# A change to a kernel

A Trainium2 kernel in raw Bass. Each change is traced through the code before it is run; then its result is given, and at the end why.

## The inputs

From the reference program:

~~~python
kernel_name = 'mk_recurrent_d1_jaxref_r8_96dd47'
~~~

The reference program's inputs, by name, type and shape:

~~~text
L0_attn_x: float32 [4, 256, 256]
L0_attn_ln1_w: float32 [256]
L0_attn_in_proj_w: float32 [4256, 256]
L0_attn_conv_w: float32 [2176, 1, 4]
L0_attn_conv_b: float32 [2176]
L0_attn_A_log: float32 [32]
L0_attn_D_param: float32 [32]
L0_attn_dt_bias: float32 [32]
L0_attn_mnorm_w: float32 [2048]
L0_attn_out_proj_w: float32 [256, 2048]
L0_attn_ln2_w: float32 [256]
L0_attn_mlp_in_w: float32 [2048, 256]
L0_attn_mlp_out_w: float32 [256, 1024]
L0_ffn_gate_w: float32 [8, 256]
L0_ffn_shared_wg: float32 [352, 256]
L0_ffn_shared_wu: float32 [352, 256]
L0_ffn_shared_wd: float32 [256, 352]
L0_ffn_exp_wg: float32 [8, 176, 256]
L0_ffn_exp_wu: float32 [8, 176, 256]
L0_ffn_exp_wd: float32 [8, 256, 176]
~~~

## The kernel

This version passes the check below. Parts that the changes do not touch are left out, as marked.

~~~python
from contextlib import ExitStack
import concourse.bass as bass
from concourse import mybir
from concourse.alu_op_type import AluOpType as ALU
ACT = mybir.ActivationFunctionType
F32 = mybir.dt.float32
F32R = mybir.dt.float32r
BF16 = mybir.dt.bfloat16
U32 = mybir.dt.uint32
AX_X = mybir.AxisListType.X
P = 128
BATCH, SEQ, HID = 4, 256, 256
TOK = BATCH * SEQ
TT = TOK // P
KH = HID // P
HEADS, HD, NST, TAPS = 32, 64, 64, 4
DIN = HEADS * HD
XCH = DIN + 2 * NST
CT = DIN // P
PAIRS = CT // 2
# ... lines 21 to 25 left out
FFP = FT * P
ROUTED_SCALE = 2.5
EPS = 1e-5
SPLIT = 3
NR = NE + 1
# ... lines 31 to 44 stand in the diff
ORDER = (0, 1, 2, 3, PAIRS, 4, 5, 6, 7)
def place(unit):
    return ORDER.index(unit)
def units_at(i, last):
    if i < 2:
        return [PAIRS - 2 + i]
    if last or i >= PAIRS:
        return []
    return ([PAIRS] if i == PAIRS - 2 else []) + [i - 2]
def convolved_at(i, last):
    return [PAIRS - 3] if i == 0 else units_at(i - 1, last)
def in_step(i, lag, prev):
# ... lines 57 to 63 stand in the diff
        if i < PAIRS:
            keys += [("xtr", i), ("z", i)]
# ... lines 66 to 72 stand in the diff
        if last and i == ROUTE_STEP:
            keys += [("gate", 0), ("gate", 1)]
        if last and i == ROUTE_STEP + 1:
            keys.append(("prob", 0))
        if last and i == COMB_STEP:
            keys += [("comb", 0), ("comb", 1)]
# ... lines 79 to 89 stand in the diff
MLP_ITEMS = MOE_ITEMS[:4]
EARLY = (("gate", 0), ("gate", 1), ("up", 0))
class Banks:
    def __init__(self):
        self.base = [0] * 8
    def phase(self, items, times=1, carried=None):
        base, seen, table = list(self.base), [0] * 8, {}
        for key, bank in items:
            table[key] = (bank, base[bank], seen[bank])
            seen[bank] += 1
        self.base = [b + times * n for b, n in zip(self.base, seen)]
        if carried is not None:
            key, bank = carried
            table[key] = (bank, base[bank], -1)
        return {k: (bank, b0, seen[bank], n) for k, (bank, b0, n) in table.items()}
# ... lines 105 to 112 stand in the diff
IN_LAST = BANKS.phase(sequence_items(True, True), 1, CARRIED)
IN_MOE = BANKS.phase(MOE_ITEMS, FT)
IN_MOE_ACC = BANKS.phase([(("acc", n), ACC + n) for n in range(4)])
IN_X1T = BANKS.phase([(("x1t", n), n) for n in range(4)])
IN_MLP = BANKS.phase(MLP_ITEMS, MT)
IN_MLP_ACC = BANKS.phase([(("acc", n), ACC + n) for n in range(4)])
def fills(table, key, it=0):
    bank, base, per, n = table[key]
    return bank, it * per + (base + n)
# ... lines 122 to 135 stand in the diff
A_LN = A_EXP + 1
# ... lines 137 to 142 stand in the diff
R_COMB = 2 + 2 * TT + 4 + 7
R_PART = R_COMB + 1
R_SPLIT = R_PART + 1
RA_HI, RA_MID = 1, 3
def build(nc, x, wx, wz, wo, wgu, wd, pack_a_in, pack_b_in, eye_in, sel_head_in, sel_exp_in, out):
    with ExitStack() as ctx:
        def sb(name, shape, dt=F32):
            return ctx.enter_context(nc.sbuf_tensor(name, shape, dt))
        def sem(name):
            return ctx.enter_context(nc.semaphore(name))
        wx_r = sb("wx_r", [P, 2, KH * XCH], F32R)
        wz_r = sb("wz_r", [P, 2, KH * DIN], F32R)
        wo_r = sb("wo_r", [P, 2, CT * HID], F32R)
        xrT = sb("xrT", [P, 2, KH, TOK], F32R)
        g_r = sb("g_r", [P, 2, 2, 512], F32R)
        wdt_r = sb("wdt_r", [P, 2, KH, P], F32R)
# ... lines 159 to 169 left out
        pack_a = sb("pack_a", [P, sum(n for _, n in PACK_A)])
        pack_b = sb("pack_b", [P, sum(n for _, n in PACK_B)])
# ... lines 172 to 176 left out
                col += n
        ident, ln1_sb, cb = small["ident"], small["ln1"], small["conv_b"]
        cw = small["conv_w"].rearrange("p (j s) -> p j s", s=TAPS)
        wdt_sb = small["wdt"].rearrange("p (k n) -> p k n", k=KH)
        wgate_sb = small["wgate"].rearrange("p (k n) -> p k n", k=KH)
# ... lines 182 to 188 stand in the diff
        st = sb("st", [P, 6, TT])
        xn_all = sb("xn_all", [P, TT, HID])
# ... lines 191 to 197 stand in the diff
        xsT_v = xsT[:, :].rearrange("p (j t) -> p j t", j=CT)
        bT = sb("bT", [NST, SEQ])
        cT = sb("cT", [NST, SEQ])
        acc = sb("acc", [P, 2, 2, SEQ])
        acc_bc = sb("acc_bc", [P, 1, SEQ])
        gsq = sb("gsq", [P, 512])
        s_sb = sb("s_sb", [P, SEQ + P])
        var_g = sb("var_g", [P, 2])
        rstd_g = sb("rstd_g", [P, 2])
# ... lines 207 to 217 stand in the diff
        hraw = arena[:, 6144:7168].rearrange("p (r n) -> p r n", r=2)
        sg = arena[:, 7168:8192].rearrange("p (r n) -> p r n", r=2)
        ssq_x1 = sb("ssq_x1", [P, TT])
        var_x1 = sb("var_x1", [P, TT])
        rstd_x1 = sb("rstd_x1", [P, TT])
        raw = [arena[:, SLOT * n:SLOT * n + SLOT] for n in range(4)]
        v, q_, neg, e, u, lnu, d, c_, f, dtT, dec, part = (
            arena[:, 4 * SLOT + SEQ * n:4 * SLOT + SEQ * (n + 1)] for n in range(12))
# ... lines 226 to 230 left out
        junk = xsT[:, 0:2048].rearrange("p (t n) -> p t n", t=TT)
        wgate_all = wgate_sb.unsqueeze(2).to_broadcast([P, KH, P // NE, NE])
        _, score, top, mask0, mask1, wsc, topf = (rk[:, 64 * n:64 * n + 64].rearrange("p (t e) -> p t e", t=TT)
                                                     for n in range(7))
        topi = rk[:, 448:512].bitcast(U32).rearrange("p (t e) -> p t e", t=TT)
# ... lines 236 to 255 left out
        v_step, a_step, p_step = sem("v_step"), sem("a_step"), sem("p_step")
# ... lines 257 to 267 left out
        def await_full(eng, table, key, it=0):
# ... lines 269 to 271 left out
        def await_free(eng, table, key, it=0):
            b, n = fills(table, key, it)
            if not (isinstance(n, int) and n == 0):
                eng.wait_ge(bank_free[b], n)
            return bank[b]
        def await_read(eng, table, key, it=0):
            b, n = fills(table, key, it)
            eng.wait_ge(bank_free[b], n + 1)
        def is_full(ins, table, key):
            ins.then_inc(bank_full[table[key][0]], 1)
        def is_free(ins, table, key):
            ins.then_inc(bank_free[table[key][0]], 1)
        def reached(eng, name, n):
            eng.wait_ge(S[name], n + CREDIT)
# ... lines 286 to 308 left out
        def at(b, n, size):
            return slice(b * n, b * n + size) if isinstance(b, int) else bass.ds(b * n, size)
# ... lines 311 to 315 left out
        def _(sp):
            sp.dma_start(xn_all[:, 0:2, :], x[:, 0:2, :]).then_inc(loaded_x[0], 16)
# ... lines 318 to 325 left out
            sp.dma_start(xn_all[:, 2:TT, :], x[:, 2:TT, :]).then_inc(loaded_x[1], 16)
# ... lines 327 to 331 left out
            for dst, src in ((pack_b, pack_b_in), (eye, eye_in), (sel_head, sel_head_in)):
                sp.dma_start(dst[:], src).then_inc(loaded_small[1], 16)
# ... lines 334 to 340 left out
            for q in range(BATCH):
                if q < 2:
                    reached(sp, "xs_ready", BATCH * UNITS)
                else:
                    await_read(sp, IN_LAST, ("xn", q - 2))
                sp.dma_start(acc[:, q % 2, :, :], x[:, 2 * q:2 * q + 2, :]).then_inc(loaded_xq[q % 2], 16)
            def weights(m, r):
                reached(sp, "gu_split", m - 1)
                sp.dma_start(raw_gu[:, r, :], wgu[at(m, P, P), :]).then_inc(loaded_gu[r], 16)
                reached(sp, "d_split", m - 1)
                sp.dma_start(raw_d[:, r, :], wd[at(m, P, P), :]).then_inc(loaded_d[r], 16)
# ... lines 352 to 358 left out
            await_read(sp, IN_LAST, ("op", 0))
# ... lines 360 to 378 left out
        def split_chunk(eng, n):
# ... lines 380 to 382 left out
            if w == 1:
                dst, hi = (wz_v[:, s, :, 512 * c:512 * c + 512] for s in (1, 0))
                src = src.rearrange("p (k n) -> p k n", k=KH)
            else:
                dst, hi = (wo_r[:, s, 1024 * c:1024 * c + 1024] for s in (1, 0))
            eng.tensor_tensor(dst, src, hi.bitcast(F32), ALU.subtract).then_inc(S["wzo_split"], 1)
        @block.vector
        def _(dve):
            steps = [0]
            def step(ins):
                steps[0] += 1
                ins.then_inc(v_step, 1)
                dve.wait_ge(v_step, steps[0])
            def many(made):
                for ins in made:
                    steps[0] += 1
                    ins.then_inc(v_step, 1)
                dve.wait_ge(v_step, steps[0])
# ... lines 401 to 405 left out
            step(dve.memset(comb_split[:], 0.0))
            def centre(g):
                a, b = LN_GROUPS[g]
                dve.wait_ge(loaded_x[g], 16)
                step(dve.reduce_sum(st[:, 0, a:b], xn_all[:, a:b, :], AX_X))
                step(dve.tensor_scalar(st[:, 1, a:b], st[:, 0, a:b], 1.0 / HID, None, ALU.mult))
                many([dve.tensor_scalar(xn_all[:, t, :], xn_all[:, t, :], st[:, 1, t:t + 1], None, ALU.subtract)
                      for t in range(a, b)])
                assert steps[0] == V_CENTRED[g], steps
            def norm_xr(g):
                a, b = LN_GROUPS[g]
                dve.wait_ge(p_step, P_RSTD * (g + 1))
# ... lines 418 to 426 stand in the diff
                for k in range(KH):
                    toks = slice(SEQ * q, SEQ * q + SEQ)
                    ins = dve.scalar_tensor_tensor(xrT[:, 1, k, toks], pb[:, 256 * k:256 * k + 256], ln1_sb[:, k:k + 1],
                                                   xrT[:, 0, k, toks].bitcast(F32), ALU.mult, ALU.subtract)
                is_free(ins, IN_SETUP, ("xr", q))
            def convolve(unit, table, it, turn, name="xp"):
                key = (name, unit)
                pb = await_full(dve, table, key, it)
                n = place(unit)
                reached(dve, "tap_ready", turn * UNITS + n + 1)
                n_tiles = 2 if unit < PAIRS else 1
                at0 = turn * CONV + n * 4 - (2 if n > place(PAIRS) else 0)
                for s in range(1, TAPS):
                    for jj in range(n_tiles):
                        if s > 1:
                            reached(dve, "conv_step", at0 + (s - 2) * n_tiles + jj + 1)
                        a = conv_place(unit)[:, jj, s:SEQ]
                        ins = dve.scalar_tensor_tensor(a, pb[:, jj * SEQ:jj * SEQ + SEQ - s],
                                                       cw[:, 2 * unit + jj, TAPS - 1 - s:TAPS - s], a, ALU.mult, ALU.add)
                        if s < TAPS - 1:
                            ins.then_inc(S["conv_step"], 1)
                is_free(ins, table, key)
            centre(0)
            centre(1)
# ... lines 451 to 457 stand in the diff
            convolve(ORDER[1], IN_FIRST, 0, 0)
            norm_xr(1)
            convolve(ORDER[2], IN_FIRST, 0, 0)
            for q in range(1, BATCH):
                split_xr(q)
# ... lines 463 to 469 stand in the diff
                rows = slice(HEADS * b, HEADS * b + HEADS)
                made.append(dve.tensor_scalar(v[rows, :], pb[rows, (b % 2) * SEQ:(b % 2) * SEQ + SEQ], dt_bias[rows, :], None,
                                              ALU.add))
            many(made)
            for n in range(2):
# ... lines 475 to 481 stand in the diff
            many([dve.tensor_scalar(d, u, -1.0, None, ALU.add), dve.tensor_scalar(f, e, -1.0, 1.0, ALU.mult, ALU.add),
                  dve.tensor_scalar(q_, v, 0.0, None, ALU.max)])
            step(dve.tensor_tensor(c_, e, d, ALU.subtract))
            step(dve.tensor_tensor(c_, c_, f, ALU.mult))
            dve.wait_ge(a_step, A_LN)
            step(dve.tensor_tensor(c_, c_, lnu, ALU.add))
            step(dve.tensor_tensor(dtT, q_, c_, ALU.add))
            assert steps[0] == V_DT
            convolve(ORDER[4], IN_FIRST, 0, 0)
            dve.wait_ge(a_step, A_DEC)
            step(dve.memset(dec[:, 0:1], 0.0))
            assert steps[0] == V_RESET
            dve.wait_ge(a_step, A_HI)
            step(dve.tensor_tensor(part, dec, hi, ALU.subtract))
            assert steps[0] == V_PART
            def by_head(s, whole):
                return [dve.tensor_copy(decay0[HEADS * s:HEADS * s + HEADS, SEQ * b:SEQ * b + SEQ],
                                        whole[HEADS * b:HEADS * b + HEADS, :]) for b in range(BATCH)]
            many(by_head(0, hi))
# ... lines 501 to 511 stand in the diff
                for ins in made:
                    r_steps[0] += 1
                    ins.then_inc(r_step, 1)
                dve.wait_ge(r_step, r_steps[0])
            def variance(key, table, it):
                pb = await_full(dve, table, key, it)
                ins = dve.tensor_scalar(var_g[:], pb[:, 0:2], 1.0 / DIN, EPS, ALU.mult, ALU.add)
                is_free(ins, table, key)
# ... lines 520 to 525 stand in the diff
                                                   ALU.mult, ALU.add)
# ... lines 527 to 548 stand in the diff
                    if last:
                        for q in XN_AT.get(i, ()):
                            dve.wait_ge(loaded_xq[q % 2], 16 * (q // 2 + 1))
                            for t in range(2):
                                tt = 2 * q + t
                                ins = dve.tensor_scalar(acc[:, q % 2, t, :], acc[:, q % 2, t, :], st[:, 1, tt:tt + 1],
                                                        st[:, 4, tt:tt + 1], ALU.subtract, ALU.mult)
                            ins.then_inc(S["xq_normed"], 1)
                    if i == 3 and prev:
                        residual(("op", -1), b - 1, table, it)
                    h = in_step(i, 1, prev)
# ... lines 560 to 617 left out
            def hidden(base, count, table, routed):
                for m, r, first, last in tiles(dve, count):
                    for u in range(2):
# ... lines 621 to 627 left out
                        await_read(dve, table, ("gate", u), m)
# ... lines 629 to 631 left out
                        dst = hraw[:, u, :]
                        ins = dve.tensor_tensor(dst, sg[:, u, :], pb[:, :], ALU.mult)
                        is_free(ins, table, ("up", u))
                        if routed:
                            pc = await_full(dve, table, ("comb", u), m)
                            await_read(dve, table, ("up", u), m)
                            ins = dve.tensor_tensor(dst, dst, pc[:, :], ALU.mult)
                            is_free(ins, table, ("comb", u))
                    if routed and isinstance(m, int) and m == 1:
                        reached(dve, "ssq_ready", 1)
                        dve.tensor_scalar(var_x1[:], ssq_x1[:], 1.0 / HID, EPS, ALU.mult, ALU.add).then_inc(S["var1_ready"], 1)
# ... lines 643 to 659 left out
            for n in range(4):
# ... lines 661 to 667 left out
                dst = xx[:, 2 * n:2 * n + 2, :]
                dve.tensor_tensor(dst, dst, prod, ALU.add).then_inc(S["out_ready"], 1)
        @block.scalar
        def _(act):
# ... lines 672 to 674 left out
            def squares(g):
                act.wait_ge(v_step, V_CENTRED[g])
                for t in range(*LN_GROUPS[g]):
                    ins = act.activation(junk[:, t, :], xn_all[:, t, :], ACT.Square, accum_out=st[:, 2, t:t + 1])
                    ins.then_inc(a_step, 1)
            def hi_xr(q):
                pb = await_full(act, IN_SETUP, ("xr", q))
                for k in range(KH):
                    ins = act.activation(xrT[:, 0, k, SEQ * q:SEQ * q + SEQ], pb[:, 256 * k:256 * k + 256], ACT.Copy,
                                         scale=ln1_sb[:, k:k + 1])
                ins.then_inc(S["xr_hi"], 1)
            def hi_chunk(n):
                w, c = divmod(n, NCH)
                act.wait_ge(loaded_raw[RAW_PLACE[n]], 16 * (n // 4 + 1))
                if w == 0:
                    a, size = WX_CHUNKS[c]
                    ins = act.activation(wx_v[:, 0, :, a:a + size], raw[c][:, 0:KH * size].rearrange("p (k n) -> p k n", k=KH),
                                         ACT.Copy)
                elif w == 1:
                    ins = act.activation(wz_v[:, 0, :, 512 * c:512 * c + 512],
                                         raw[RAW_PLACE[n]][:, 0:1024].rearrange("p (k n) -> p k n", k=KH), ACT.Copy)
                else:
                    reached(act, "wo_scaled", c + 1)
                    ins = act.activation(wo_r[:, 0, 1024 * c:1024 * c + 1024], raw[RAW_PLACE[n]][:, 0:1024], ACT.Copy)
                ins.then_inc(S["chunk_hi"], 1)
            def first_tap(unit, table, it, turn, name="xp"):
                pb = await_full(act, table, (name, unit), it)
                if unit == PAIRS:
                    gone = place(PAIRS) + 1 - UNITS
                else:
                    gone = place(unit - 2) + 1 if unit > 1 else unit - 1
                if not (isinstance(turn, int) and turn == 0 and gone <= 0):
                    reached(act, "xs_ready", turn * UNITS + gone)
                for jj in range(2 if unit < PAIRS else 1):
                    ins = act.activation(conv_place(unit)[:, jj, :], pb[:, jj * SEQ:jj * SEQ + SEQ], ACT.Identity,
                                         bias=cb[:, 2 * unit + jj:2 * unit + jj + 1],
                                         scale=cw[:, 2 * unit + jj, TAPS - 1:TAPS])
                ins.then_inc(S["tap_ready"], 1)
            def silu_conv(unit, table, it, name="xp"):
                await_read(act, table, (name, unit), it)
# ... lines 715 to 727 left out
            first_tap(ORDER[0], IN_FIRST, 0, 0)
            hi_chunk(3)
            first_tap(ORDER[1], IN_FIRST, 0, 0)
            hi_chunk(4)
            hi_chunk(5)
            act.wait_ge(a_step, A_SQUARES[1])
            silu_conv(ORDER[0], IN_FIRST, 0)
            first_tap(ORDER[2], IN_FIRST, 0, 0)
            act.wait_ge(loaded_small[1], SMALL[1])
            act.activation(wdt_r[:, 0], wdt_sb, ACT.Copy).then_inc(S["small_hi"], 1)
            for q in range(1, BATCH):
                hi_xr(q)
            hi_chunk(6)
            silu_conv(ORDER[1], IN_FIRST, 0)
            first_tap(ORDER[3], IN_FIRST, 0, 0)
            hi_chunk(7)
            silu_conv(ORDER[2], IN_FIRST, 0)
            first_tap(ORDER[4], IN_FIRST, 0, 0)
# ... lines 746 to 757 stand in the diff
            act.wait_ge(v_step, V_RESET)
            act.activation(hi, dec, ACT.Copy).then_inc(a_step, 1)
            pb = await_full(act, IN_SETUP, ("dtt", 0))
            is_free(act.activation(dt_tok[:, :, :].rearrange("p c n -> p (c n)"), pb[:, 0:2 * P], ACT.Copy), IN_SETUP,
# ... lines 762 to 769 stand in the diff
            def hi_gu(m, r):
                act.wait_ge(loaded_gu[r], (m - r) * 8 + 16)
                act.activation(wgu_r[:, r, 0].rearrange("p k g n -> p (k g n)"), raw_gu[:, r, :], ACT.Copy)\
                   .then_inc(S["gu_hi"], 1)
            def hi_d(m, r):
                act.wait_ge(loaded_d[r], (m - r) * 8 + 16)
# ... lines 776 to 786 stand in the diff
                        if i == 0:
                            reached(act, "xdt_ready", b * PAIRS)
                            act.activation(dt_seq[:], dt_tok[:, :, at(b, HEADS, HEADS)], ACT.Copy).then_inc(S["dt_ready"], 1)
                            reached(act, "dt_ready", b + 1)
                        for c in range(2):
                            for n in range(4):
                                cols = slice(HD * n, HD * n + HD)
                                ins = act.activation(xdt[:, i % 2, c, cols], pb[:, c * 256 + HD * n:c * 256 + HD * n + HD],
                                                     ACT.Copy, scale=dt_seq[:, c, 4 * i + n:4 * i + n + 1])
# ... lines 796 to 804 left out
                    if i == 0:
# ... lines 806 to 808 left out
                        ins = act.activation(s_sb[:], pb[:, 0:SEQ + P], ACT.Copy)
                        is_free(ins, table, ("s", 0))
                    for q in XN_AT.get(i, ()) if last else ():
                        pb = await_full(act, table, ("xn", q), it)
                        ins = act.activation(xnT[:, 0, :, SEQ * q:SEQ * q + SEQ], pb[:, :].rearrange("p (k t) -> p k t", k=KH),
                                             ACT.Copy)
                        ins.then_inc(S["xn_hi"], 1)
                    if last and i == 3:
                        act.activation(wgate_r[:, 0].rearrange("p k (c e) -> p k c e", e=NE), wgate_all, ACT.Copy)\
                           .then_inc(S["small_hi"], 1)
                    if last and i == ROUTE_STEP:
                        for n in range(2):
# ... lines 821 to 826 stand in the diff
                        if h == 0:
                            if prev:
                                await_full(act, table, ("ssq", -1), it)
                            dst = gsq[:, :]
                        else:
                            if h != 1 or prev:
                                reached(act, "gsq_ready", sums(b, h - 2 if h != 1 else -1))
                            dst = sq[:, h % 2, :]
                        act.activation(dst, y_sb[:, h % 2, :], ACT.Square).then_inc(S["sq_ready"], 1)
                        reached(act, "op_done", b * PAIRS + h - 1)
                        act.activation(g_r[:, 0, h % 2, :], y_sb[:, h % 2, :], ACT.Copy).then_inc(S["g_hi"], 1)
                    for unit in convolved_at(i, last):
                        own = i < 3
                        if unit < PAIRS and (prev or not own):
                            await_read(act, table, ("y", -1 if own else unit), it)
                        silu_conv(unit, table, it, "xp" if i > 0 else "carried")
                    if last and i == COMB_STEP:
# ... lines 844 to 847 left out
                        await_read(act, table, ("comb", 0), it)
                        await_read(act, table, ("comb", 1), it)
                        act.activation(comb_split[0:NR, :], combT[0:NR, :], ACT.Copy).then_inc(ra_step, 1)
                    if last and i == COMB_STEP + 1:
                        act.wait_ge(r_step, R_PART)
                        act.activation(cmid[0:NR, 0:TOK], cpart[0:NR, :], ACT.Copy).then_inc(ra_step, 1)
                        act.wait_ge(ra_step, RA_HI + 1)
                        act.activation(comb_split[32:32 + NR, :], cmid[0:NR, 0:TOK], ACT.Copy).then_inc(ra_step, 1)
            def hidden(base, count, table, routed):
                made = ("comb" if routed else "up")
                for m, r, first, last in tiles(act, count):
# ... lines 859 to 873 left out
                    if routed and isinstance(m, int) and m == 1:
                        await_read(act, IN_LAST, ("op", 0))
# ... lines 876 to 885 left out
            def high_half(table, made, m, u, r, n):
                await_read(act, table, (made, u), m)
                reached(act, "down_done", n - 4)
                act.activation(hid[:, r, 0, u * HALF:u * HALF + HALF], hraw[:, u, :], ACT.Copy).then_inc(S["h_hi"], 1)
            hidden(0, FT, IN_MOE, True)
            for q in range(4):
                pb = await_full(act, IN_X1T, ("x1t", q))
                for k in range(KH):
                    ins = act.activation(x1T[:, 0, k, SEQ * q:SEQ * q + SEQ], pb[:, 256 * k:256 * k + 256], ACT.Copy,
                                         scale=ln2_sb[:, k:k + 1])
# ... lines 896 to 898 left out
        def _(pool):
# ... lines 900 to 903 left out
            def step(ins):
                steps[0] += 1
                ins.then_inc(p_step, 1)
                pool.wait_ge(p_step, steps[0])
            for g, (a, b) in enumerate(LN_GROUPS):
                pool.wait_ge(a_step, A_SQUARES[g])
# ... lines 910 to 940 left out
            await_read(pool, IN_SETUP, ("dtt", 0))
# ... lines 942 to 945 left out
            def root(key, table, it):
                await_read(pool, table, key, it)
                pool.tensor_tensor(rstd_g[:], var_g[:], power[:, 0:2], ALU.pow).then_inc(S["rstd_ready"], 1)
            for b, table, it, prev, last in sequences(pool):
                for i in steps_of(last):
# ... lines 951 to 962 stand in the diff
                    if i == 2 and prev:
                        root(("ssq", -1), table, it)
                    h = in_step(i, 2, prev)
                    if h is not None:
# ... lines 967 to 969 left out
                    h = in_step(i, 1, prev)
                    if h is not None:
                        await_read(pool, table, ("y", h), it)
                        if h >= 0:
                            await_read(pool, table, ("z", h), it)
# ... lines 975 to 977 left out
                        pool.tensor_tensor(yv, yv, sz[:, h % 2, :], ALU.mult).then_inc(S["g_ready"], 1)
                    h = in_step(i, 2, prev)
                    if h is not None and h != 0:
# ... lines 981 to 983 left out
                        pool.tensor_tensor(gsq[:], gsq[:], sq[:, h % 2, :], ALU.add).then_inc(S["gsq_ready"], 1)
                    if i == PAIRS + 2:
                        root(("ssq", 0), table, it)
            for base, count, routed in ((0, FT, True), (FT, MT, False)):
                for m, r, first, last in tiles(pool, count):
# ... lines 989 to 994 left out
                    if not routed and first:
                        for n in range(4):
                            await_read(pool, IN_MOE_ACC, ("acc", n))
                        reached(pool, "x1r_ready", 1)
                        pool.tensor_tensor(xn_all[:], xn_all[:], gm, ALU.mult).then_inc(S["xx_step"], 1)
                    if not routed and isinstance(m, int) and m == 1:
                        reached(pool, "xx_step", 1)
                        pool.wait_ge(loaded_xx, 16)
                        pool.tensor_tensor(xx, xx, xn_all[:], ALU.add).then_inc(S["xx_step"], 1)
        @block.tensor
        def _(pe):
# ... lines 1006 to 1008 left out
            def transposes(table, key, it, tile):
                pb = await_free(pe, table, key, it)
# ... lines 1011 to 1014 left out
            def transpose_xr(q):
                pe.wait_ge(v_step, V_XR[0 if q == 0 else 1])
                transposes(IN_SETUP, ("xr", q), 0, lambda c: xr_tile(2 * q + c))
# ... lines 1018 to 1022 left out
            def project_x(unit, table, it, tokens):
                pb = await_free(pe, table, ("xp", unit), it)
# ... lines 1025 to 1034 left out
            await_read(pe, IN_SETUP, ("xr", 0))
# ... lines 1036 to 1041 left out
            for q in range(1, BATCH):
                await_read(pe, IN_SETUP, ("xr", q))
            pe.wait_ge(v_step, V_WDT)
            for n in range(2):
                pb = await_free(pe, IN_SETUP, ("dt", n))
# ... lines 1047 to 1053 left out
            pe.wait_ge(v_step, V_DT)
            pb = await_free(pe, IN_SETUP, ("dtt", 0))
# ... lines 1056 to 1059 left out
            pe.wait_ge(v_step, V_DECAY)
            def squares_sum(key, done, table, it):
                pb = await_free(pe, table, key, it)
# ... lines 1063 to 1068 left out
            def product_of(name, m, r, u, table, src, base):
                toks = slice(u * HALF, u * HALF + HALF)
                pb = await_free(pe, table, (name, u), m)
# ... lines 1072 to 1080 left out
                is_full(ins, table, (name, u))
            for b, table, it, prev, last in sequences(pe):
                toks = at(b, SEQ, SEQ)
                nxt = None if last else at(b + 1, SEQ, SEQ)
                for i in steps_of(last):
                    if i < PAIRS:
                        pb = await_free(pe, table, ("xtr", i), it)
                        if i > 3:
                            reached(pe, "xs_ready", b * UNITS + place(i) + 1)
                        for c in range(2):
                            for jj in range(2):
# ... lines 1092 to 1110 stand in the diff
                        for jj in range(2):
                            ins = project(pb[:, jj * SEQ:jj * SEQ + SEQ], wz_v, (2 * i + jj) * P, toks)
                        is_full(ins, table, ("z", i))
                    h = in_step(i, 1, prev)
                    if h is not None:
                        r = h % 2
                        pb = await_free(pe, table, ("y", h), it)
# ... lines 1118 to 1120 left out
                        for jj in range(2):
                            for hh in range(2):
                                n = 2 * jj + hh
                                rows = slice(HD * hh, HD * hh + HD)
                                pe.matmul(pb[rows, jj * SEQ:jj * SEQ + SEQ], xdt[:, r, 0, n * HD:n * HD + HD], m0[:, r, n, :],
                                          start=True, stop=False)
                                ins = pe.matmul(pb[rows, jj * SEQ + P:jj * SEQ + SEQ], xdt[:, r, 1, n * HD:n * HD + HD],
                                                m1[:, r, n, :], start=False, stop=True)
                        is_full(ins, table, ("y", h))
                    if i == 0:
                        reached(pe, "xs_ready", b * UNITS + place(PAIRS) + 1)
                        pb = await_free(pe, table, ("s", 0), it)
# ... lines 1133 to 1142 left out
                    if last and i == ROUTE_STEP:
                        reached(pe, "wgate_split", 1)
                        for q in range(BATCH):
                            await_read(pe, table, ("xn", q), it)
                        for n in range(2):
                            pb = await_free(pe, table, ("gate", n), it)
# ... lines 1149 to 1152 left out
                    if last and i == ROUTE_STEP + 1:
                        pb = await_free(pe, table, ("prob", 0), it)
                        for n in range(2):
                            await_read(pe, table, ("gate", n), it)
# ... lines 1157 to 1160 left out
                    if h is not None:
                        if h == 0:
                            if prev:
                                await_read(pe, table, ("op", -1), it)
                            else:
                                await_read(pe, IN_SETUP, ("dtt", 0))
# ... lines 1167 to 1178 left out
                        if h % PAIRS == PAIRS - 1:
                            reached(pe, "op_done", b * PAIRS + h + 1)
                            pe.sem_inc(bank_full[OPB], 1)
                    if last and i == COMB_STEP:
                        pe.wait_ge(r_step, R_COMB)
                        for n in range(2):
                            pb = await_free(pe, table, ("comb", n), it)
# ... lines 1186 to 1193 left out
            def hidden(base, count, table, acc_table, routed):
                src = xnT if routed else x1T
                def down(m, r, u, first, last, n):
                    if u == 0:
                        reached(pe, "d_split", m + (base + 1))
                    if first:
                        for h in (2 * u, 2 * u + 1):
                            await_free(pe, acc_table, ("acc", h))
# ... lines 1202 to 1215 left out
                for m, r, first, last in tiles(pe, count):
# ... lines 1217 to 1222 left out
                    for u in range(2):
                        if not routed and first:
                            for q in (2 * u, 2 * u + 1):
                                await_read(pe, IN_X1T, ("x1t", q))
# ... lines 1227 to 1240 left out
def kernel(**inputs):
    import numpy as np
# ... lines 1243 to 1245 left out
    a = {k: np.asarray(v) for k, v in inputs.items()}
    f32, bf16 = np.float32, ml_dtypes.bfloat16
# ... lines 1248 to 1250 left out
    gate_rows = np.concatenate([a["L0_ffn_exp_wg"].reshape(NE * FF, HID), a["L0_ffn_shared_wg"]])
    up_rows = np.concatenate([a["L0_ffn_exp_wu"].reshape(NE * FF, HID), a["L0_ffn_shared_wu"]])
    down_rows = np.concatenate([a["L0_ffn_exp_wd"].transpose(0, 2, 1).reshape(NE * FF, HID), a["L0_ffn_shared_wd"].T])
    pad = FFP - gate_rows.shape[0]
    gate_rows, up_rows, down_rows = (np.pad(w, ((0, pad), (0, 0))) for w in (gate_rows, up_rows, down_rows))
    owner = np.minimum(np.arange(FFP) // FF, NE)
    sel_exp = np.zeros((SPLIT * 32, FFP), bf16)
    sel_head = np.zeros((SPLIT * HEADS, HEADS), bf16)
# ... lines 1259 to 1269 stand in the diff
    gate_all, up_all = np.concatenate([gate_rows, mlp[:INTER]]), np.concatenate([up_rows, mlp[INTER:]])
    gu = np.stack([gate_all, up_all]).reshape(2, FT + MT, P, KH, P)
    small = {
        "ident": np.eye(P, dtype=f32),
        "ln1": a["L0_attn_ln1_w"].reshape(KH, P).T,
        "conv_w": a["L0_attn_conv_w"].reshape(CT + 1, P, TAPS).transpose(1, 0, 2),
        "conv_b": a["L0_attn_conv_b"].reshape(CT + 1, P).T,
        "wdt": np.tile(rows(proj[2 * DIN + 2 * NST:].T, KH), (1, 1, BATCH)),
        "wgate": rows(a["L0_ffn_gate_w"].T, KH),
        "iota": np.broadcast_to(np.arange(NE, dtype=f32), (P, TT, NE)),
        "d_col": np.repeat(a["L0_attn_D_param"], HD).reshape(CT, P).T,
        "mnorm": a["L0_attn_mnorm_w"].reshape(CT, P).T,
        "ln2": a["L0_attn_ln2_w"].reshape(KH, P).T,
        "dt_bias": np.tile(a["L0_attn_dt_bias"], BATCH),
        "a_log": np.tile(a["L0_attn_A_log"], BATCH),
    }
    arrays = {
        "x": a["L0_attn_x"].reshape(TT, P, HID).transpose(1, 0, 2),
# ... lines 1288 to 1300 left out
    for name, arr in arrays.items():
        arr = np.ascontiguousarray(arr)
        feed[f"in_{name}_dram"] = arr
        args.append(nc.dram_tensor(f"in_{name}_dram", arr.shape, mybir.dt.from_np(arr.dtype), kind="ExternalInput").ap())
# ... lines 1305 to 1309 left out
~~~

## The check

Each version is built for the chip and then run in the instruction-level simulator with its race detector on. The run must end, and the outputs must be finite and agree with the reference within bounds. A version can fail by a data race, a semaphore race, a deadlock, NaN or inf, wrong values, a read of memory that it has not written, or a refusal by the build. The simulator fills memory that was never written with NaN and refuses most reads of bytes that still belong to an earlier tile.

## Change 1, to the kernel above

~~~diff
--- before.py
+++ after.py
@@ -31,14 +31,14 @@
 HALF = TOK // 2
 CREDIT = 4
 CONV = PAIRS * 4 + 2
-RING = (0, 1, 2)
-BC0A, BC0B, BC1, YB, OPB = 3, 4, 5, 6, 7
+RING = (0, 1, 2, 5)
+BCA, BCB, YB, OPB = 3, 4, 6, 7
 GATE, UP, COMB, ACC = 0, 2, 3, 4
 WX_CHUNKS = [(0, 512), (512, 512), (1024, 512), (1536, XCH - 1536)]
 NCH = 4
 RAW_PLACE = (0, 1, 2, 3) + (0, 2, 3, 1) * 2
 SLOT = KH * (XCH - 1536)
-SETUP = [(("xr", 0), 6), (("xr", 1), 3), (("xr", 2), 4), (("xr", 3), 5), (("dt", 0), 6), (("dt", 1), 3),
+SETUP = [(("xr", 0), 6), (("xr", 1), 3), (("xr", 2), 4), (("xr", 3), 7), (("dt", 0), 6), (("dt", 1), 3),
          (("dtt", 0), 7)]
 ROUTE_STEP, COMB_STEP = 6, 8
 XN_AT = {3: (0, 1), 5: (2, 3)}
@@ -57,7 +57,7 @@
     h = i - lag
     return h if (0 <= h < PAIRS or (h < 0 and prev)) else None
 def first_projection():
-    return [(("xp", u), RING[(n + 2) % 3]) for n, u in enumerate(ORDER[:place(PAIRS - 3) + 1])]
+    return [(("xp", u), RING[(n + 1) % 4]) for n, u in enumerate(ORDER[:place(PAIRS - 3) + 1])]
 def sequence_items(prev, last):
     keys, ys = [], []
     for i in range(PAIRS + 3 if last else PAIRS):
@@ -66,7 +66,7 @@
         if i == 0:
             keys.append(("s", 0))
         if i == 2:
-            keys.append(("ssq", -1) if prev else None)
+            keys += [("ssq", -1) if prev else None, None]
         keys += [("xp", u) for u in units_at(i, last)]
         if last:
             keys += [("xn", q) for q in XN_AT.get(i, ())]
@@ -79,11 +79,11 @@
         h = in_step(i, 1, prev)
         if h is not None:
             ys.append((("y", h), YB))
-    items = [(k, RING[n % 3]) for n, k in enumerate(keys) if k]
+    items = [(k, RING[n % 4]) for n, k in enumerate(keys) if k]
     for i in range(PAIRS):
-        items += [(("bc0a", i), BC0A), (("bc0b", i), BC0B), (("bc1", i), BC1)]
+        items += [(("bca", i), BCA), (("bcb", i), BCB)]
     if last:
-        items.append((("ssq", 0), BC0A))
+        items.append((("ssq", 0), BCA))
     return items + ys + ([(("op", -1), OPB)] if prev else []) + ([(("op", 0), OPB)] if last else [])
 MOE_ITEMS = [(("gate", u), GATE + u) for u in range(2)] + [(("up", u), UP) for u in range(2)] + [
     (("comb", u), COMB) for u in range(2)]
@@ -105,8 +105,8 @@
 BANKS = Banks()
 IN_SETUP = BANKS.phase(SETUP)
 IN_FIRST = BANKS.phase(first_projection())
-CARRIED = (("carried", PAIRS - 3), RING[2])
-assert all([k for k, b in items if b == RING[2]][-1] == ("xp", PAIRS - 3)
+CARRIED = (("carried", PAIRS - 3), RING[3])
+assert all([k for k, b in items if b == RING[3]][-1] == ("xp", PAIRS - 3)
            for items in (first_projection(), sequence_items(False, False), sequence_items(True, False)))
 IN_BEGIN = BANKS.phase(sequence_items(False, False), 1, CARRIED)
 IN_SEQ = BANKS.phase(sequence_items(True, False), BATCH - 2, CARRIED)
@@ -122,14 +122,14 @@
 LN_GROUPS = ((0, 2), (2, TT))
 P_RSTD = 8
 V_CENTRED = [1 + 2 + 2, 1 + 4 + TT]
-V_XR = [V_CENTRED[1] + 2, V_CENTRED[1] + 4 + TT - 2]
+V_XR = [V_CENTRED[1] + 2, V_CENTRED[1] + TT]
 V_WDT = V_XR[1] + 1
-V_NEG = V_WDT + (TT - 2) + BATCH + 1
+V_NEG = V_WDT + BATCH + 1
 V_U = V_NEG + 1
 V_DT = V_U + 7
 V_RESET = V_DT + 1
 V_PART = V_RESET + 1
-V_DECAY = V_PART + BATCH + 1 + 2 * BATCH + 2
+V_DECAY = V_PART + BATCH + 1 + 2 * BATCH
 A_SQUARES = [2, TT]
 A_NEGA = TT + 2
 A_EXP = A_NEGA + 1
@@ -137,6 +137,7 @@
 A_DEC = A_LN + 1
 A_HI = A_DEC + 1
 A_MID = A_HI + 1
+A_XN = A_MID + TT
 PACK_A = (("ident", P), ("ln1", KH), ("conv_w", (CT + 1) * TAPS), ("conv_b", CT + 1))
 PACK_B = (("wdt", KH * P), ("wgate", KH * NE), ("iota", TT * NE), ("d_col", CT), ("mnorm", CT), ("ln2", KH),
           ("dt_bias", 1), ("a_log", 1))
@@ -182,7 +183,7 @@
         iota = small["iota"].rearrange("p (t e) -> p t e", t=TT)
         dcol, mn, ln2_sb = small["d_col"], small["mnorm"], small["ln2"]
         dt_bias, neg_a = small["dt_bias"], small["a_log"]
-        eye = sb("eye", [P, 2, 512])
+        eye = sb("eye", [P, 2 * SEQ])
         sel_head = sb("sel_head", [SPLIT * HEADS, HEADS], BF16)
         ones = sb("ones", [P, 1])
         power = sb("power", [P, TT])
@@ -191,7 +192,6 @@
         dt_tok = sb("dt_tok", [P, 2, BATCH * HEADS])
         dt_seq = sb("dt_seq", [P, 2, HEADS])
         decay0 = sb("decay0", [SPLIT * HEADS, TOK], BF16)
-        decay1 = sb("decay1", [SPLIT * HEADS, BATCH * P], BF16)
         comb_split = sb("comb_split", [SPLIT * 32, TOK], BF16)
         rk = sb("rk", [P, 672])
         xsT = sb("xsT", [P, CT * SEQ])
@@ -207,11 +207,10 @@
         arena = sb("arena", [P, 8192])
         m0 = arena[:, 0:2048].rearrange("p (r h t) -> p r h t", r=2, h=4)
         m1 = arena[:, 2048:3072].rearrange("p (r h t) -> p r h t", r=2, h=4)
-        xtok = arena[:, 3072:4096].rearrange("p (r c n) -> p r c n", r=2, c=2)
-        xdt = arena[:, 4096:5120].rearrange("p (r c n) -> p r c n", r=2, c=2)
+        sq = arena[:, 4096:5120].rearrange("p (r n) -> p r n", r=2)
+        xdt = arena[:, 7168:8192].rearrange("p (r c n) -> p r c n", r=2, c=2)
         sz = arena[:, 5120:6144].rearrange("p (r n) -> p r n", r=2)
         y_sb = arena[:, 6144:7168].rearrange("p (r n) -> p r n", r=2)
-        sq = arena[:, 7168:8192].rearrange("p (r n) -> p r n", r=2)
         gm = arena[:, 0:2048].rearrange("p (q n) -> p q n", q=TT)
         xx = arena[:, 2048:4096].rearrange("p (q n) -> p q n", q=TT)
         x1r = arena[:, 4096:6144].rearrange("p (q n) -> p q n", q=TT)
@@ -418,9 +417,6 @@
                 many([dve.tensor_scalar(xr_tile(t), xn_all[:, t, :], st[:, 5, t:t + 1], None, ALU.mult)
                       for t in range(a, b)])
                 assert steps[0] == V_XR[g], steps
-            def norm_xn(g):
-                many([dve.tensor_scalar(xn_all[:, t, :], xn_all[:, t, :], st[:, 4, t:t + 1], None, ALU.mult)
-                      for t in range(*LN_GROUPS[g])])
             def split_xr(q):
                 pb = await_full(dve, IN_SETUP, ("xr", q))
                 reached(dve, "xr_hi", q + 1)
@@ -451,7 +447,6 @@
             norm_xr(0)
             split_wx(dve, 0, "wx_split")
             split_xr(0)
-            norm_xn(0)
             split_wx(dve, 1, "wx_split")
             split_wx(dve, 2, "wx_split")
             convolve(ORDER[0], IN_FIRST, 0, 0)
@@ -463,7 +458,7 @@
             reached(dve, "small_hi", 1)
             many([dve.tensor_tensor(wdt_r[:, 1], wdt_sb, wdt_r[:, 0].bitcast(F32), ALU.subtract)])
             assert steps[0] == V_WDT, (steps, V_WDT)
-            norm_xn(1)
+            convolve(ORDER[3], IN_FIRST, 0, 0)
             made = []
             for b in range(BATCH):
                 pb = await_full(dve, IN_SETUP, ("dt", b // 2))
@@ -475,7 +470,6 @@
                 dve.sem_inc(bank_free[IN_SETUP[("dt", n)][0]], 1)
             step(dve.scalar_tensor_tensor(neg, v, -1.0, v, ALU.mult, ALU.min))
             assert steps[0] == V_NEG
-            convolve(ORDER[3], IN_FIRST, 0, 0)
             dve.wait_ge(a_step, A_EXP)
             step(dve.tensor_scalar(u, e, 1.0, None, ALU.add))
             assert steps[0] == V_U
@@ -501,11 +495,9 @@
             dve.wait_ge(a_step, A_MID)
             step(dve.tensor_tensor(lo, part, mid, ALU.subtract))
             many(by_head(1, mid) + by_head(2, lo))
-            step(dve.tensor_copy(decay1[:, :].rearrange("h (b t) -> h b t", b=BATCH),
-                                 decay0[:, :].rearrange("h (b c t) -> h b c t", b=BATCH, c=2)[:, :, 1, :]))
-            step(dve.memset(decay1[:, :].rearrange("h (b t) -> h b t", b=BATCH)[:, :, 0:1], 0.0))
             assert steps[0] == V_DECAY, (steps, V_DECAY)
             convolve(ORDER[5], IN_FIRST, 0, 0)
+            convolve(PAIRS - 3, IN_BEGIN, 0, 0, "carried")
             split_chunk(dve, 11)
             r_steps = [0]
             def route(made):
@@ -520,6 +512,7 @@
             def residual(key, seq, table, it):
                 pb = await_full(dve, table, key, it)
                 reached(dve, "rstd_ready", seq + 1)
+                dve.wait_ge(a_step, A_XN)
                 for c in range(2):
                     xc = xn_all[:, at(seq, 2, 2), :][:, c, :]
                     ins = dve.scalar_tensor_tensor(xc, pb[:, c * HID:c * HID + HID], rstd_g[:, c:c + 1], xc,
@@ -527,22 +520,24 @@
                 is_free(ins, table, key)
             for b, table, it, prev, last in sequences(dve):
                 for i in steps_of(last):
-                    for unit in convolved_at(i, last):
+                    for unit in convolved_at(i, last) if i > 0 or prev else ():
                         convolve(unit, table, it, b if i < 3 else b + 1, "xp" if i > 0 else "carried")
                     if i == 0 and not prev:
                         reached(dve, "wzo_split", 2 * NCH)
                     if i < PAIRS:
                         r = i % 2
                         slot_free(dve, table, i, it)
-                        scans = (("bc0a", m0[:, r, 0:2, :], 0), ("bc0b", m0[:, r, 2:4, :], 0), ("bc1", m1[:, r, :, :], 1))
-                        for name, dst, e_ in scans:
+                        for n, name in enumerate(("bca", "bcb")):
                             pa = await_full(dve, table, (name, i), it)
-                            ins = dve.tensor_tensor_scan(dst.rearrange("p h t -> p (h t)"), pa[:, :], eye[:, e_, :],
-                                                         0.0, ALU.mult, ALU.add)
+                            dst = m0[:, r, 2 * n:2 * n + 2, :].rearrange("p h t -> p (h t)")
+                            dve.tensor_tensor_scan(dst, pa[:, :], eye[:], 0.0, ALU.mult, ALU.add)
+                            for hh in range(2):
+                                ins = dve.tensor_tensor_scan(m1[:, r, 2 * n + hh, :], pa[:, hh * SEQ + P:hh * SEQ + SEQ],
+                                                             ident, 0.0, ALU.mult, ALU.add)
                             is_free(ins, table, (name, i))
                         if i == 0:
                             await_read(dve, table, ("s", 0), it)
-                        await_read(dve, table, ("bc0a", i), it)
+                        await_read(dve, table, ("bca", i), it)
                         mm = m0[:, r, 0:2, :]
                         dve.tensor_tensor(mm, mm, s_sb[:, 0:SEQ].unsqueeze(1).to_broadcast([P, 2, SEQ]), ALU.mult)\
                            .then_inc(S["m0_ready"], 1)
@@ -746,12 +741,11 @@
             act.activation(neg_a, neg_a, ACT.Exp).then_inc(a_step, 1)
             act.wait_ge(a_step, A_SQUARES[1] + 1)
             act.mul(neg_a, neg_a, -1.0).then_inc(a_step, 1)
-            hi_chunk(8)
             act.wait_ge(v_step, V_NEG)
             act.activation(e, neg, ACT.Exp).then_inc(a_step, 1)
             act.wait_ge(v_step, V_U)
             act.activation(lnu, u, ACT.Ln).then_inc(a_step, 1)
-            hi_chunk(9)
+            hi_chunk(8)
             act.wait_ge(v_step, V_DT)
             act.wait_ge(a_step, A_NEGA)
             act.activation(dec, dtT, ACT.Exp, scale=neg_a).then_inc(a_step, 1)
@@ -762,8 +756,10 @@
                     ("dtt", 0))
             act.wait_ge(v_step, V_PART)
             act.activation(mid, part, ACT.Copy).then_inc(a_step, 1)
+            hi_chunk(9)
             first_tap(ORDER[5], IN_FIRST, 0, 0)
             silu_conv(ORDER[3], IN_FIRST, 0)
+            first_tap(PAIRS - 3, IN_BEGIN, 0, 0, "carried")
             hi_chunk(10)
             hi_chunk(11)
             silu_conv(ORDER[4], IN_FIRST, 0)
@@ -776,11 +772,11 @@
                 act.activation(wd_r[:, r, 0, :], raw_d[:, r, :], ACT.Copy).then_inc(S["d_hi"], 1)
             for b, table, it, prev, last in sequences(act):
                 for i in steps_of(last):
-                    for unit in convolved_at(i, last):
+                    for unit in convolved_at(i, last) if i > 0 or prev else ():
                         first_tap(unit, table, it, b if i < 3 else b + 1, "xp" if i > 0 else "carried")
                     if i == 0 and not prev:
                         silu_conv(ORDER[5], IN_FIRST, 0)
-                        reached(act, "wzo_split", 2 * NCH)
+                        act.wait_ge(v_step, V_DECAY)
                     if i < PAIRS:
                         pb = await_full(act, table, ("xtr", i), it)
                         slot_free(act, table, i, it)
@@ -821,6 +817,8 @@
                             pb = await_full(act, table, ("gate", n), it)
                             ins = act.activation(probT[:, 512 * n:512 * n + 512], pb[0:NE, :], ACT.Exp, scale=-1.0)
                             is_free(ins, table, ("gate", n))
+                    if not prev:
+                        act.activation(xn_all[:, i, :], xn_all[:, i, :], ACT.Copy, scale=st[:, 4, i:i + 1]).then_inc(a_step, 1)
                     h = in_step(i, 2, prev)
                     if h is not None:
                         reached(act, "g_ready", b * PAIRS + h + 1)
@@ -951,12 +949,11 @@
                     if i < PAIRS:
                         r = i % 2
                         slot_free(pool, table, i, it)
-                        await_read(pool, table, ("bc0b", i), it)
+                        await_read(pool, table, ("bcb", i), it)
                         if i == 0:
                             await_read(pool, table, ("s", 0), it)
                         mm = m0[:, r, 2:4, :]
                         pool.tensor_tensor(mm, mm, s_sb[:, 0:SEQ].unsqueeze(1).to_broadcast([P, 2, SEQ]), ALU.mult)
-                        await_read(pool, table, ("bc1", i), it)
                         ins = pool.tensor_tensor(m1[:, r, :, :], m1[:, r, :, :],
                                                  s_sb[:, SEQ:SEQ + P].unsqueeze(1).to_broadcast([P, 4, P]), ALU.mult)
                         ins.then_inc(S["m_rest_ready"], 1)
@@ -1092,19 +1089,13 @@
                                 ins = pe.transpose(pb[:, c * 256 + jj * P:c * 256 + jj * P + P],
                                                    xsT_v[:, 2 * i + jj, c * P:c * P + P], ident)
                         is_full(ins, table, ("xtr", i))
-                        for n, name in enumerate(("bc0a", "bc0b")):
+                        for n, name in enumerate(("bca", "bcb")):
                             pb = await_free(pe, table, (name, i), it)
                             for hh in range(2):
                                 h = 4 * i + 2 * n + hh
                                 ins = pe.matmul(pb[:, hh * SEQ:hh * SEQ + SEQ], sel_head[:, h:h + 1].to_broadcast([SPLIT * HEADS, P]),
                                                 decay0[:, toks], start=True, stop=True)
                             is_full(ins, table, (name, i))
-                        pb = await_free(pe, table, ("bc1", i), it)
-                        for hh in range(4):
-                            h = 4 * i + hh
-                            ins = pe.matmul(pb[:, hh * P:hh * P + P], sel_head[:, h:h + 1].to_broadcast([SPLIT * HEADS, P]),
-                                            decay1[:, at(b, P, P)], start=True, stop=True)
-                        is_full(ins, table, ("bc1", i))
                         if i % 2 == 0 and not prev:
                             reached(pe, "wzo_split", i // 2 + 1)
                         pb = await_free(pe, table, ("z", i), it)
@@ -1259,11 +1250,9 @@
     for s in range(SPLIT):
         sel_exp[32 * s + owner, np.arange(FFP)] = 1
         sel_head[HEADS * s + np.arange(HEADS), np.arange(HEADS)] = 1
-    eye = np.zeros((P, 2, 512), f32)
+    eye = np.zeros((P, 2 * SEQ), f32)
     for h in range(2):
-        eye[np.arange(P), 0, h * SEQ + np.arange(P)] = 1
-    for h in range(4):
-        eye[np.arange(P), 1, h * P + np.arange(P)] = 1
+        eye[np.arange(P), h * SEQ + np.arange(P)] = 1
     wxT = rows(proj[DIN:2 * DIN + 2 * NST].T, KH)
     wzT = rows(proj[:DIN].T, KH)
     mlp = a["L0_attn_mlp_in_w"]
~~~

### Trace

1. Hunks in diff order.
 - RING grows to banks 0, 1, 2, 5. BCA=3 and BCB=4 replace three bc banks. xr3 moves from bank 5 to 7.
 - `first_projection` and `sequence_items` use modulo 4, with a second None at i=2. CARRIED uses RING[3].
 - V_XR, V_NEG and V_DECAY shrink. A_XN is added.
 - eye becomes [P,512] and decay1 goes. In the arena xtok goes, sq moves to 4096:5120 and xdt to 7168:8192.
 - DVE: `norm_xn` and the decay1 writes go, convolve(ORDER[3]) moves earlier, the carried convolve moves into setup, `residual` waits A_XN, and the scans are rewritten.
 - ACT: hi_chunk(8) and (9) move later, the carried first_tap moves into setup, the wzo_split wait becomes V_DECAY, and tile scaling of xn_all is added.
 - Pool drops the bc1 wait; PE drops the bc1 matmuls; the host builds a smaller eye.

2. Do the v_step constants match the steps? memset 1; centre(0) gives 5; centre(1) gives 13 = V_CENTRED[1]. norm_xr(0) adds 2: 15 = V_XR[0]. norm_xr(1) adds 6: 21 = 13+8. wdt gives 22. Four dt adds and neg give 27 = V_NEG. u 28; 3+1+1+1+1 gives 35 = V_DT; reset 36; part 37; then 4+1+8 gives 50 = V_PART+13 = V_DECAY. The asserts hold.

3. Are the a_step values right? TT=8: NEGA 10, EXP 11, LN 12, DEC 13, HI 14, MID 15. hi_chunk increments chunk_hi, so moving it alters none of these. The eight new scalings in the first sequence end at 23 = A_XN. Printed increments of a_step all come from ACT.

4. Ring for the first projections: units 0,1,2,3,8,4,5 go to banks 1,2,5,0,1,2,5. Unit 5 ends on bank 5 = RING[3]. Sequence keys count 4+3+5+3+3+3+4+3 = 28, so xp5 has index 27, and 27%4=3. The assert holds with and without prev, because both Nones keep the length.
 IN_BEGIN's carried entry has bank 5 base 2, n=-1, hence fill 1, the second fill: unit 5's.

5. Can the ring deadlock PE? Each fill now waits for the item four indices back instead of three. In the last sequence comb0 and comb1 sit at 28 and 29, on banks 0 and 1; their old indices 27 and 28 modulo 3 gave the same banks. xp6 at index 3 takes bank 5 after carried; DVE frees it in setup for the first sequence and at i=0 afterwards. The dependence is looser or unchanged throughout.

6. xr3 and dtt on bank 7: PE's dtt fill waits for one free, given by `split_xr(3)`, which precedes V_WDT. PE's later `await_read(pe, IN_SETUP, ("dtt", 0))` then wants bank_free[7] at 2, which ACT's dt_tok copy gives. Op numbering follows from Banks.

7. Moved convolves. DVE order is 0,1,2,3,8,4,5, equal to ORDER, so conv_step offsets keep their meaning. convolve(ORDER[3]) needs tap_ready 4, given by `first_tap(ORDER[3])`, which lies before ACT's V_NEG wait. No cycle there.
 The carried tap: gone = place(3)+1 = 4, and ACT has just issued silu_conv(ORDER[3]), the fourth xs_ready. DVE waits tap_ready 7, the seventh tap. At i=0 both engines skip it under `if i > 0 or prev else ()`, so it is neither doubled nor lost. Its silu_conv still runs in step 0. If PE projects unit 5 only after V_DECAY (that line is left out), V_DECAY needs A_MID, which precedes this tap on ACT, and DVE reaches V_DECAY before its own convolve.

8. hi_chunk(8), (9): order 8,9,10,11 is kept, so RAW_PLACE counts stand. The `v_step` waits newly before them on ACT are V_NEG, V_U, V_DT, V_RESET and V_PART, and the printed DVE path to those has no chunk-8 wait. Pool's chunk order is left out; ACT's dt_tok copy, whose increment its printed dtt wait needs, now comes before hi_chunk(9), so that increment cannot be blocked by it.

9. Arena. SLOT=1280, raw slots cover 0:5120 and setup temporaries 5120:8192. The new xdt covers f, dtT, dec and part (7168, 7424, 7680, 7936). Could ACT write xdt while DVE reads part? `act.wait_ge(v_step, V_DECAY)` precedes it, and the `lo` step is counted in 50. PE's read of dtT finished before ACT saw dtt full.
 sq now covers 4096:5120, raw slot 3, while ACT no longer waits for wzo_split. The first sq write is h=1 at i=3, after `reached(act, "g_ready", b * PAIRS + h + 1)`. g_ready needs y, y needs m0, and DVE writes m0 only after `reached(dve, "wzo_split", 2 * NCH)`. That chain orders the splits' raw reads ahead of sq.
 sz and y_sb overlay setup scratch only, below V_DECAY.

10. Arena reuse after the sequences: sg (7168:8192) now overlays xdt. ACT has passed g_ready for h=7, after y(7) was read, so PE's xdt reads are finished. x1r (4096:6144) overlays sq; its writer is left out, but the printed op-0 wait follows rstd, which follows ssq, gsq and Pool's last sq read.

11. Scans. m0: eye has ones at h*256+p, and column 0 of each decay row is zero from `dec[:, 0:1]`, so the second head restarts. m1: each head is scanned alone from 0.0 with ident over pa columns 128..255. Before t=p the state is 0, at p it is 1, afterwards it is the product of decays. The old zeroed first column is unnecessary with separate scans. ident is [P,128], matching both other operands; only one tensor input is PSUM, as the Trainium skill's PSUM page requires for VectorE.

12. Removed bc1 wait. Pool multiplies all four m1 heads after `await_read(pool, table, ("bcb", i), it)`. The bcb increment is on the last m1 scan, and the bca scans precede it in the VectorE queue, which the skill's PSUM page calls strict FIFO. FIFO alone is not a visibility claim, so bca is checked separately: its own last scan increments bank 3, and DVE waits on that (`("bca", i)`) only after bcb's scans. The bcb event comes from the last scan; the kernel elsewhere signals a run of writes by its last instruction, as in the xdt copies. No reordering of VectorE completion is stated.

13. xn_all scaling. ACT writes tile i at i=0..7 of the first sequence. DVE's norm_xr reads finished before V_DECAY. st[:,4] comes through p_step, awaited by DVE before V_XR, hence before V_DECAY. `residual` first runs at b=1, i=3, behind `dve.wait_ge(a_step, A_XN)`; ACT reaches 23 without needing it. All eight tiles are covered once.

14. Left-out lines might name xtok or decay1; no printed use remains. eye is DMAed whole with the new shape. SBUF use shrinks.

15. Weighing: no fault is found. The riskiest new access is sq over raw slot 3 without ACT's old wait, closed by the g_ready chain from DVE's wzo_split wait; next is the in-place xn_all scaling, closed by A_XN. The forecast is a pass.

Verdict before the run: it passes the check (chance of passing: 86 in 100).

### Result

The version passed the check.

## Why change 1 passed

A near version deadlocked:

~~~text
DeadlockException: Deadlock detected!
simulate(): machine quiescent with 49 timeline(s) still parked — deadlock:
  core 0 I-1631: parked on SemWait { wait: SyncWait { sync_type: semaphore, id: 105, ant_name: Some("bank_full5"), wait_mode: sem_ge_imm, wait_value: Some(2), wait_reg: None }, receive_overhead_ns: 4 }
  core 0 I-236: parked on SemWait { wait: SyncWait { sync_type: semaphore, id: 105, ant_name: Some("bank_full5"), wait_mode: sem_ge_imm, wait_value: Some(2), wait_reg: None }, receive_overhead_ns: 11 }
[cut]
~~~

From that version to this one:

~~~diff
--- before.py
+++ after.py
@@ -39,5 +39,5 @@
 RAW_PLACE = (0, 1, 2, 3) + (0, 2, 3, 1) * 2
 SLOT = KH * (XCH - 1536)
-SETUP = [(("xr", 0), 6), (("xr", 1), 3), (("xr", 2), 4), (("xr", 3), 5), (("dt", 0), 6), (("dt", 1), 3),
+SETUP = [(("xr", 0), 6), (("xr", 1), 3), (("xr", 2), 4), (("xr", 3), 7), (("dt", 0), 6), (("dt", 1), 3),
          (("dtt", 0), 7)]
 ROUTE_STEP, COMB_STEP = 6, 8
~~~

The place most likely to break is bank 5, which `RING = (0, 1, 2, 5)` adds to the ring. `first_projection` gives units 0, 1, 2 banks 1, 2, 5. `(("xr", 3), 7)` keeps setup off bank 5, so unit 2 is its fill 0 and PE waits for no free.

In the near version `(("xr", 3), 5)` is fill 0 and unit 2 is fill 1. PE may write unit 2 only at bank_free[5] of 1, which comes from `is_free(ins, IN_SETUP, ("xr", q))` in `split_xr(3)`. DVE issues that after `convolve(ORDER[2], IN_FIRST, 0, 0)`, which waits for unit 2 itself. ACT likewise has `first_tap(ORDER[2], IN_FIRST, 0, 0)` ahead of `hi_xr(3)`. Both readers want bank_full5 at 2, the value on which I-1631 and I-236 are parked. Those are likely these two; the message names no engine, and PE's wait is likely in the cut part.

Bank 7 is safe. Its next item, dtt, is filled after V_DT, and `split_xr(3)` lies before V_WDT, so that free never depends on dtt. The rule comes from the code: a bank's next fill must not be awaited by an engine ahead of its own release of the previous fill.

The trace in hindsight. The forecast was right. Step 6 came nearest: it showed that bank 7's dtt fill gets its free from `split_xr(3)`. Step 4 placed unit 2 on bank 5, yet step 5 compared only ring items with one another, and no step asked what xr3 on bank 5 would do while `convolve(ORDER[2])` precedes `split_xr(3)`. The real risk was therefore closed only in part. Steps 7, 8, 10 and 14 touched left-out lines: PE's projection order, Pool's chunk order, x1r's writer and possible uses of xtok or decay1. The simulator pass settles these for that run only; the order of VectorE writes assumed in step 12 stays not run on a chip.

To carry over. When a PSUM bank joins a rotation, list every setup item on it. For each, check that no engine waits for the bank's next fill ahead of the instruction by which it frees the earlier one.
